# A change to a kernel

A Trainium2 kernel in Tile. Each change is traced through the code before it is run; then its result is given, and at the end why.

## The reference

~~~python
import numpy as np
import jax
import jax.numpy as jnp
def _softmax(x, axis=-1):
    return jax.nn.softmax(x, axis=axis)
def _gelu(x):
    return jax.nn.gelu(x, approximate=True)
def _silu(x):
    return jax.nn.silu(x)
def _sigmoid(x):
    return jax.nn.sigmoid(x)
def _layernorm(x, axis=-1, eps=1e-5):
    m = jnp.mean(x, axis=axis, keepdims=True)
    v = jnp.var(x, axis=axis, keepdims=True)
    return (x - m) / jnp.sqrt(v + eps)
def _scatter_add(tgt, idx, src, axis=0):
    return tgt.at[idx].add(src)
def _segment_sum(src, seg, n):
    return jax.ops.segment_sum(src, seg, n)
kernel_name = 'mk_adj_preln_d1_adj_1024_03d2e8'
def setup_inputs(seed: int = 0):
    np.random.seed(seed)
    _w = jnp.asarray
    def _rec_inputs():
        import jax
        import jax.numpy as jnp
        _gk = jax.random.key(seed)
        x = 7.22e-05 + 1 * jax.random.normal(jax.random.fold_in(_gk, 1), (3327, 1024), jnp.float32)
        _a = jax.random.bernoulli(jax.random.fold_in(_gk, 2), 0.00240457, (3327, 3327))
        _a = jnp.logical_or(_a, jnp.swapaxes(_a, -1, -2))
        _a = jnp.logical_or(_a, jnp.eye(3327, dtype=bool))
        adj = _a.astype(jnp.int32)
        return x, adj
    x, adj = _rec_inputs()
    def _L0_gnn_setup():
        import jax, jax.numpy as jnp
        import numpy as np
        N, D, O = (8192, 1024, 1024)
        key = jax.random.key(seed)
        ks = jax.random.split(key, 6)
        s = 1.0 / np.sqrt(D)
        x = jax.random.normal(ks[0], (N, D), dtype=jnp.float32)
        adj = jax.random.randint(ks[1], (N, N), 0, 2, dtype=jnp.int32)
        Wf = jax.random.normal(ks[2], (D, D), dtype=jnp.float32) * s
        Wg = jax.random.normal(ks[3], (D, D), dtype=jnp.float32) * s
        W = jax.random.normal(ks[4], (D, O), dtype=jnp.float32) * s
        bf = jnp.zeros((D,), dtype=jnp.float32)
        bg = jnp.zeros((D,), dtype=jnp.float32)
        bW = jnp.zeros((O,), dtype=jnp.float32)
        return {'x': x, 'adj': adj, 'Wf': Wf, 'bf': bf, 'Wg': Wg, 'bg': bg, 'W': W, 'bW': bW}
    _L0_gnn_all = _L0_gnn_setup()
    _L0_gnn_in = {k: v for k, v in _L0_gnn_all.items() if k in ('Wf', 'bf', 'Wg', 'bg', 'W', 'bW', )}
    del _L0_gnn_all
    return {
        "x": x,
        "adj": adj,
        "L0_gnn_Wf": _L0_gnn_in["Wf"],
        "L0_gnn_bf": _L0_gnn_in["bf"],
        "L0_gnn_Wg": _L0_gnn_in["Wg"],
        "L0_gnn_bg": _L0_gnn_in["bg"],
        "L0_gnn_W": _L0_gnn_in["W"],
        "L0_gnn_bW": _L0_gnn_in["bW"],
    }
def reference(x, adj, L0_gnn_Wf, L0_gnn_bf, L0_gnn_Wg, L0_gnn_bg, L0_gnn_W, L0_gnn_bW):
    import jax
    import jax.numpy as jnp
    def _L0_gnn_ref(x, adj, Wf, bf, Wg, bg, W, bW):
        import jax, jax.numpy as jnp
        import numpy as np
        N, D, O = (8192, 1024, 1024)
        NEG = jnp.float32(-9000000000000000.0)
        f = x @ Wf + bf
        g = x @ Wg + bg
        e = jax.nn.relu(f @ g.T)
        scores = jnp.where(adj > 0, e, NEG)
        attention = jax.nn.softmax(scores, axis=1)
        x_W = x @ W + bW
        return attention @ x_W
    h = jnp.maximum(_layernorm(x, axis=-1), 0.0)
    x = x + _L0_gnn_ref(h, adj, L0_gnn_Wf, L0_gnn_bf, L0_gnn_Wg, L0_gnn_bg, L0_gnn_W, L0_gnn_bW)
    return x
~~~

## The kernel

This version passes the check below.

~~~python
from contextlib import ExitStack
import concourse.bass as bass
import concourse.tile as tile
from concourse import mybir
from concourse.masks import make_identity, make_lower_triangular, make_upper_triangular
from concourse._compat import with_exitstack
FP = mybir.dt.float32
I32 = mybir.dt.int32
AF = mybir.ActivationFunctionType
ALU = mybir.AluOpType
AX = mybir.AxisListType
PSUM = bass.MemoryType.PSUM
DRAM = bass.MemoryType.DRAM
NEG = -9000000000000000.0
BIG = 3.0e38
EPS = 1e-5
BF = mybir.dt.bfloat16
SEG = 16
KM = 40
KL = 24
MORE = 2
NBIN = 48
CAPS = [37, 25, 23, 22, 21, 21, 20, 20, 19, 19, 18, 18, 17, 17, 17, 16, 16, 15, 15, 15, 14, 14, 13, 13, 12, 11]
ORDER = [24, *range(24), 25]
ONE_CHUNK = 16
AHEAD = 3
LAG = 4
@with_exitstack
def dense_path(
    ctx: ExitStack,
    tc: tile.TileContext,
    x: bass.AP,
    adj: bass.AP,
    Wf: bass.AP,
    bf: bass.AP,
    Wg: bass.AP,
    bg: bass.AP,
    W: bass.AP,
    bW: bass.AP,
    out: bass.AP,
):
    nc = tc.nc
    N, D = x.shape
    O = W.shape[1]
    P = 128
    CB = 512
    KD = D // P
    NT = (N + P - 1) // P
    NB = (N + CB - 1) // CB
    TPB = CB // P
    OH = O // CB
    R = 2
    def rows(t):
        return min(P, N - t * P)
    def cols(b):
        return min(CB, N - b * CB)
    const = ctx.enter_context(tc.tile_pool(name="const", bufs=1))
    big = ctx.enter_context(tc.tile_pool(name="big", bufs=1))
    dram = ctx.enter_context(tc.tile_pool(name="dram", bufs=1, space=DRAM))
    ident = const.tile([P, P], FP, name="ident")
    make_identity(nc, ident)
    eps = const.tile([P, 1], FP, name="eps")
    nc.gpsimd.memset(eps, EPS)
    bf_sb = const.tile([P, KD], FP, name="bf_sb")
    bg_sb = const.tile([P, KD], FP, name="bg_sb")
    T = [big.tile([P, KD, cols(b)], FP, name=f"T{b}") for b in range(NB)]
    xw_d = [dram.tile([rows(t), O], FP, name=f"xw_d{t}") for t in range(NT)]
    fT_d = [dram.tile([P, KD, rows(t)], FP, name=f"fT_d{t}") for t in range(NT)]
    with tc.tile_pool(name="weights", bufs=2) as wpool:
        def load_weight(w, name):
            w_sb = wpool.tile([P, KD, w.shape[1]], FP, tag="w", name=name)
            for k in range(KD):
                nc.gpsimd.dma_start(w_sb[:, k, :], w[k * P : (k + 1) * P, :])
            return w_sb
        with tc.tile_pool(name="ln", bufs=3) as ln, tc.tile_pool(name="lnc", bufs=1) as lnc, tc.tile_pool(
            name="p_tr", bufs=3, space=PSUM
        ) as p_tr, tc.tile_pool(name="p_xw", bufs=4, space=PSUM) as p_xw:
            bW_sb = lnc.tile([P, O], FP, name="bW_sb")
            def normed_T(t):
                n = rows(t)
                xt = ln.tile([P, D], FP, name="xt")
                nc.sync.dma_start(xt[:n], x[t * P : t * P + n, :])
                st = ln.tile([P, D // CB, 6], FP, name="st")
                for c in range(D // CB):
                    nc.vector.bn_stats(st[:n, c, :], xt[:n, c * CB : (c + 1) * CB])
                mv = ln.tile([P, 2], FP, name="mv")
                nc.vector.bn_aggr(mv[:n], st[:n])
                rstd = ln.tile([P, 1], FP, name="rstd")
                nc.scalar.activation(rstd[:n], mv[:n, 1:2], AF.Sqrt, bias=eps[:n])
                nc.vector.reciprocal(rstd[:n], rstd[:n])
                nc.vector.tensor_scalar(
                    xt[:n], xt[:n], mv[:n, 0:1], rstd[:n], op0=ALU.subtract, op1=ALU.mult
                )
                b, c0 = t // TPB, (t % TPB) * P
                for k0 in range(0, KD, 4):
                    ps = p_tr.tile([P, 4, P], FP, name="ps_tr")
                    for k in range(4):
                        nc.tensor.transpose(
                            ps[:, k, :n], xt[:n, (k0 + k) * P : (k0 + k + 1) * P], ident[:n, :n]
                        )
                    nc.scalar.activation(T[b][:, k0 : k0 + 4, c0 : c0 + n], ps[:, :, :n], AF.Relu)
            def xw_rows(t):
                n = rows(t)
                b, c0 = t // TPB, (t % TPB) * P
                xw = ln.tile([P, O], FP, name="xw")
                for o in range(OH):
                    ps = p_xw.tile([P, CB], FP, name="ps_xw")
                    for k in range(KD):
                        nc.tensor.matmul(
                            ps[:n],
                            T[b][:, k, c0 : c0 + n],
                            W_sb[:, k, o * CB : (o + 1) * CB],
                            start=(k == 0),
                            stop=(k == KD - 1),
                        )
                    nc.vector.tensor_add(
                        xw[:n, o * CB : (o + 1) * CB], ps[:n], bW_sb[:n, o * CB : (o + 1) * CB]
                    )
                nc.sync.dma_start(xw_d[t], xw[:n])
            W_sb = load_weight(W, "W_sb")
            nc.gpsimd.dma_start(bW_sb, bass.AP(tensor=bW.tensor, offset=bW.offset, ap=[[0, P], [1, O]]))
            nc.gpsimd.dma_start(bf_sb, bf.rearrange("(k p) -> p k", p=P))
            nc.gpsimd.dma_start(bg_sb, bg.rearrange("(k p) -> p k", p=P))
            Wf_sb = load_weight(Wf, "Wf_sb")
            normed_T(0)
            for t in range(NT):
                if t + 1 < NT:
                    normed_T(t + 1)
                xw_rows(t)
        with tc.tile_pool(name="stage", bufs=2) as stage, tc.tile_pool(
            name="p_fg", bufs=8, space=PSUM
        ) as p_fg:
            def project_T(b, w_sb, bias):
                n = cols(b)
                s = stage.tile([P, KD, CB], FP, name="s")
                for d in range(KD):
                    ps = p_fg.tile([P, CB], FP, name="ps_fg")
                    for k in range(KD):
                        nc.tensor.matmul(
                            ps[:, :n],
                            w_sb[:, k, d * P : (d + 1) * P],
                            T[b][:, k, :],
                            start=(k == 0),
                            stop=(k == KD - 1),
                        )
                    nc.scalar.activation(s[:, d, :n], ps[:, :n], AF.Identity, bias=bias[:, d : d + 1])
                return s
            for b in range(NB):
                s = project_T(b, Wf_sb, bf_sb)
                for t in range(b * TPB, min(NT, (b + 1) * TPB)):
                    c0 = (t % TPB) * P
                    nc.sync.dma_start(fT_d[t], s[:, :, c0 : c0 + rows(t)])
            Wg_sb = load_weight(Wg, "Wg_sb")
            for b in range(NB):
                s = project_T(b, Wg_sb, bg_sb)
                nc.vector.tensor_copy(T[b], s[:, :, : cols(b)])
    fpool = ctx.enter_context(tc.tile_pool(name="fT", bufs=2))
    spool = ctx.enter_context(tc.tile_pool(name="scores", bufs=2))
    ptpool = ctx.enter_context(tc.tile_pool(name="PT", bufs=1))
    apool = ctx.enter_context(tc.tile_pool(name="adj", bufs=3))
    mpool = ctx.enter_context(tc.tile_pool(name="limit", bufs=2))
    xwpool = ctx.enter_context(tc.tile_pool(name="xw", bufs=4))
    opool = ctx.enter_context(tc.tile_pool(name="res", bufs=2))
    small = ctx.enter_context(tc.tile_pool(name="small", bufs=4))
    p_s = ctx.enter_context(tc.tile_pool(name="p_s", bufs=2, space=PSUM))
    p_t = ctx.enter_context(tc.tile_pool(name="p_t", bufs=2, space=PSUM))
    p_o = ctx.enter_context(tc.tile_pool(name="p_o", bufs=1, space=PSUM))
    def attention(t):
        n = rows(t)
        fT = fpool.tile([P, KD, P], FP, name="fT")
        nc.sync.dma_start(fT[:, :, :n], fT_d[t])
        S = spool.tile([P, N], FP, name="S")
        mx = small.tile([P, NB], FP, name="mx")
        for b in range(NB):
            w = cols(b)
            a = apool.tile([P, CB], I32, name="a")
            nc.gpsimd.dma_start(a[:n, :w], adj[t * P : t * P + n, b * CB : b * CB + w])
            lim = mpool.tile([P, CB], FP, name="lim")
            nc.vector.tensor_scalar(lim[:n, :w], a[:n, :w], 0.0, BIG, op0=ALU.is_gt, op1=ALU.mult)
            nc.vector.tensor_scalar(lim[:n, :w], lim[:n, :w], NEG, None, op0=ALU.add)
            ps = p_s.tile([P, CB], FP, name="ps_s")
            for k in range(KD):
                nc.tensor.matmul(
                    ps[:n, :w], fT[:, k, :n], T[b][:, k, :], start=(k == 0), stop=(k == KD - 1)
                )
            sb = S[:n, b * CB : b * CB + w]
            nc.vector.scalar_tensor_tensor(sb, ps[:n, :w], 0.0, lim[:n, :w], op0=ALU.max, op1=ALU.min)
            nc.vector.tensor_reduce(mx[:n, b : b + 1], sb, AX.X, ALU.max)
        nmx = small.tile([P, 1], FP, name="nmx")
        nc.vector.tensor_reduce(nmx[:n], mx[:n], AX.X, ALU.max, negate=True)
        rs = small.tile([P, 1], FP, name="rs")
        nc.scalar.activation(S[:n], S[:n], AF.Exp, bias=nmx[:n], accum_out=rs[:n])
        nc.vector.reciprocal(rs[:n], rs[:n])
        return S, rs
    def transpose(t, S, PT):
        n = rows(t)
        c0 = (t % R) * P
        for g, j0 in enumerate(range(0, NT, 4)):
            js = range(j0, min(NT, j0 + 4))
            ps = p_t.tile([P, 4, P], FP, name="ps_t")
            for j in js:
                nc.tensor.transpose(
                    ps[: rows(j), j - j0, :n], S[:n, j * P : j * P + rows(j)], ident[:n, :n]
                )
            full = sum(rows(j) == P for j in js)
            for m, i0, i1 in ((P, 0, full), (rows(js[-1]), full, len(js))):
                if i1 > i0:
                    to, of = PT[:m, j0 + i0 : j0 + i1, c0 : c0 + n], ps[:m, i0:i1, :n]
                    if g % 2:
                        nc.scalar.copy(to, of)
                    else:
                        nc.vector.tensor_copy(to, of)
    def output(ts, PT, rss):
        acc = {
            (t, o): p_o.tile([P, CB], FP, name=f"acc{t % R}_{o}") for t in ts for o in range(OH)
        }
        for j in range(NT):
            m = rows(j)
            xw = xwpool.tile([P, O], FP, name="xw2")
            nc.sync.dma_start(xw[:m], xw_d[j])
            for t in ts:
                n = rows(t)
                c0 = (t % R) * P
                for o in range(OH):
                    nc.tensor.matmul(
                        acc[t, o][:n],
                        PT[:m, j, c0 : c0 + n],
                        xw[:m, o * CB : (o + 1) * CB],
                        start=(j == 0),
                        stop=(j == NT - 1),
                    )
        for t in ts:
            n = rows(t)
            r = opool.tile([P, O], FP, name="r")
            nc.gpsimd.dma_start(r[:n], x[t * P : t * P + n, :])
            for o in range(OH):
                ro = r[:n, o * CB : (o + 1) * CB]
                nc.vector.scalar_tensor_tensor(
                    ro, acc[t, o][:n], rss[t][:n], ro, op0=ALU.mult, op1=ALU.add
                )
            nc.gpsimd.dma_start(out[t * P : t * P + n, :], r[:n])
    S, rss = {}, {}
    PT = None
    for t in range(NT + 1):
        if t < NT:
            S[t], rss[t] = attention(t)
        if t:
            u = t - 1
            if u % R == 0:
                PT = ptpool.tile([P, NT, R * P], FP, name="PT")
            transpose(u, S[u], PT)
            if u % R == R - 1 or u == NT - 1:
                output(range(u - u % R, u + 1), PT, rss)
@with_exitstack
def edge_path(ctx: ExitStack, tc: tile.TileContext, x, adj, Wf, bf, Wg, bg, W, bW, out, flag):
    nc = tc.nc
    N, D = x.shape
    O = W.shape[1]
    P = 128
    CB = 512
    KD = D // P
    QB = 342
    QW = 3 * QB
    NT = (N + P - 1) // P
    OH = O // CB
    SW = -(-N // SEG)
    PW = KL + 1
    def rows(t):
        return min(P, N - t * P)
    def pieces(t):
        n = rows(t)
        m = n - n % 16
        return [(0, m), (m, n - m)] if 0 < m < n else [(0, n)]
    const = ctx.enter_context(tc.tile_pool(name="const", bufs=1))
    wts = ctx.enter_context(tc.tile_pool(name="wts", bufs=1))
    dram = ctx.enter_context(tc.tile_pool(name="dram", bufs=1, space=DRAM))
    hd = dram.tile([N, D], FP, name="hd")
    pd = dram.tile([N, PW], I32, name="pd")
    cd = dram.tile([N, SEG * 8], FP, name="cd")
    ident = const.tile([P, P], FP, name="ident")
    make_identity(nc, ident)
    iotak = const.tile([P, KM], FP, name="iotak")
    nc.gpsimd.iota(iotak, pattern=[[1, KM]], base=0, channel_multiplier=0, allow_small_or_imprecise_dtypes=True)
    bads = const.tile([P, 3], FP, name="bads")
    nc.gpsimd.memset(bads, 0.0)
    perm = const.tile([P, NT], I32, name="perm")
    final = const.tile([P, 1], I32, name="final")
    A_sb = wts.tile([P, KD, QW], FP, name="A_sb")
    vb = wts.tile([P, QW], FP, name="vb")
    with ExitStack() as part1:
        pool1 = lambda name, bufs, **kw: part1.enter_context(tc.tile_pool(name=name, bufs=bufs, **kw))
        c1 = pool1("c1", 1)
        wrow = pool1("wrow", 2)
        wT = pool1("wT", 2)
        ln = pool1("ln", 6)
        lnj = pool1("lnj", 1)
        kpool = pool1("key", 5)
        cpool = pool1("cand", 2)
        candp = pool1("candp", 4)
        p_tr = pool1("p_tr", 2, space=PSUM)
        p_mm = pool1("p_mm", 4, space=PSUM)
        p_c = pool1("p_c", 1, space=PSUM)
        eps = c1.tile([P, 1], FP, name="eps")
        nc.gpsimd.memset(eps, EPS)
        HW = SEG // 2 * SW
        iotaj = c1.tile([P, HW], FP, name="iotaj")
        nc.gpsimd.iota(iotaj, pattern=[[1, HW]], base=1, channel_multiplier=0, allow_small_or_imprecise_dtypes=True)
        iotap = c1.tile([P, P], FP, name="iotap")
        nc.gpsimd.iota(iotap, pattern=[[1, P]], base=0, channel_multiplier=0, allow_small_or_imprecise_dtypes=True)
        held = p_c.tile([P, NBIN + KL + SEG * 8], FP, name="held")
        iotad, lst, pos = held[:, :NBIN], held[:, NBIN : NBIN + KL], held[:, NBIN + KL :]
        nc.vector.tensor_copy(iotad, iotap[:, :NBIN])
        part = c1.tile([P, 1], FP, name="part_no")
        nc.gpsimd.iota(part, pattern=[[0, 1]], base=0, channel_multiplier=1, allow_small_or_imprecise_dtypes=True)
        tri = c1.tile([P, P], BF, name="tri")
        make_upper_triangular(nc, tri, val=1.0, diag=False)
        low = c1.tile([P, P], BF, name="low")
        make_lower_triangular(nc, low, val=1.0, diag=True)
        onesd = c1.tile([P, NBIN], FP, name="onesd")
        nc.gpsimd.memset(onesd, 1.0)
        pay = c1.tile([P, NT, PW], I32, name="pay")
        deg = pay.bitcast(FP)[:, :, KL]
        half = c1.tile([P, 1], FP, name="half")
        cnt = c1.tile([P, NT], FP, name="cnt")
        rp = c1.tile([P, NT], FP, name="rp")
        oh = c1.tile([P, NT, NBIN], BF, name="oh")
        nc.gpsimd.memset(deg, 1.0)
        nc.gpsimd.memset(cnt, 1.0)
        nc.gpsimd.memset(rp, float(P * 2 * NT))
        nc.gpsimd.memset(oh[:, NT - 1, :], 0.0)
        pre = p_c.tile([P, NBIN], FP, name="pre")
        rs, xs, stats, cands = {}, {}, {}, {}
        def load(t):
            n = rows(t)
            r = rs[t] = kpool.tile([P, N], FP, name="r")
            xt = xs[t] = ln.tile([P, D], FP, name="xt")
            for b, m in pieces(t):
                nc.sync.dma_start(r.bitcast(I32)[b : b + m], adj[t * P + b : t * P + b + m, :])
            for b, m in pieces(t):
                nc.sync.dma_start(xt[b : b + m], x[t * P + b : t * P + b + m, :])
        def degrees(t):
            n, r = rows(t), rs[t]
            a = r.bitcast(I32)
            for i, (b, e) in enumerate([(0, HW), (HW, N)] if t >= NT - 2 else [(0, N)]):
                to = deg[:n, t : t + 1] if not i else half[:n]
                nc.scalar.activation(r[:n, b:e], a[:n, b:e], AF.Sign, accum_out=to)
                if i:
                    nc.scalar.activation(deg[:n, t : t + 1], deg[:n, t : t + 1], AF.Identity, bias=half[:n])
        def keys(t):
            n, r = rows(t), rs[t]
            for b, e in ((0, HW), (HW, N)):
                nc.gpsimd.tensor_mul(r[:n, b:e], r[:n, b:e], iotaj[:n, : e - b])
        def measured(t):
            n, xt = rows(t), xs[t]
            stats[t] = ln.tile([P, 1], FP, name="nmr"), ln.tile([P, 1], FP, name="rstd")
            if t % 2:
                st = lnj.tile([P, D // CB, 6], FP, name="st")
                for c in range(D // CB):
                    nc.vector.bn_stats(st[:n, c, :], xt[:n, c * CB : (c + 1) * CB])
                xs[t, 0] = mv = ln.tile([P, 2], FP, name="mv")
                nc.vector.bn_aggr(mv[:n], st[:n])
        def rooted(t):
            n, xt = rows(t), xs[t]
            nmr, rstd = stats[t]
            if t % 2:
                mv = xs[t, 0]
                nc.scalar.activation(nmr[:n], mv[:n, 0:1], AF.Copy, scale=-1.0)
                nc.scalar.activation(rstd[:n], mv[:n, 1:2], AF.Sqrt, bias=eps[:n])
            else:
                sums = lnj.tile([P, 2], FP, name="sums")
                j = lnj.tile([P, D], BF, name="lnj")
                nc.scalar.activation(j[:n], xt[:n], AF.Copy, accum_out=sums[:n, 0:1])
                nc.scalar.activation(nmr[:n], sums[:n, 0:1], AF.Copy, scale=-1.0 / D)
                j = lnj.tile([P, D], BF, name="lnj")
                nc.scalar.activation(j[:n], xt[:n], AF.Square, bias=nmr[:n], accum_out=sums[:n, 1:2])
                nc.scalar.activation(rstd[:n], sums[:n, 1:2], AF.Sqrt, bias=eps[:n], scale=1.0 / D)
        def inverted(t):
            rstd = stats[t][1]
            nc.vector.reciprocal(rstd[: rows(t)], rstd[: rows(t)])
        def scaled(t):
            n, xt = rows(t), xs[t]
            nmr, rstd = stats[t]
            nc.scalar.activation(nmr[:n], nmr[:n], AF.Copy, scale=rstd[:n])
            nc.scalar.activation(xt[:n], xt[:n], AF.Relu, bias=nmr[:n], scale=rstd[:n])
            for b, m in pieces(t):
                nc.scalar.dma_start(hd[t * P + b : t * P + b + m, :], xt[b : b + m])
        def left(t):
            for b, m in pieces(t):
                nc.scalar.dma_start(cd[t * P + b : t * P + b + m, :], cands[t][b : b + m])
        def edges(t):
            n, r = rows(t), rs[t]
            cand = cands[t] = candp.tile([P, SEG * 8], FP, name="cand")
            for s in range(SEG):
                nc.vector.max(cand[:n, s * 8 : s * 8 + 8], r[:n, s * SW : min(N, (s + 1) * SW)])
            nc.vector.tensor_scalar(
                pos[:n], cand[:n], 0.0, None, op0=ALU.is_gt, op1=ALU.add, accum_out=cnt[:n, t : t + 1]
            )
            upper = slice(SEG // 2 * 8, None)
            nc.vector.scalar_tensor_tensor(
                cand[:n, upper], pos[:n, upper], float(HW), cand[:n, upper], op0=ALU.mult, op1=ALU.add
            )
            for i in range(0, KL, 8):
                nc.vector.max(lst[:n, i : i + 8], cand[:n])
                if i + 8 < KL:
                    nc.vector.match_replace(cand[:n], lst[:n, i : i + 8], cand[:n], 0.0)
            nc.vector.tensor_scalar(pay[:n, t, :KL], lst[:n], 1.0, -1.0, op0=ALU.max, op1=ALU.add)
            nc.vector.tensor_scalar(oh[:n, t, :], iotad[:n], deg[:n, t : t + 1], None, op0=ALU.is_equal)
        def counted(t):
            n = rows(t)
            nc.tensor.matmul(pre, tri, oh[:, t, :], start=(t == 0), stop=False, skip_group_check=True)
            hit = cpool.tile([P, NBIN], FP, name="hit")
            nc.vector.scalar_tensor_tensor(
                hit[:n], pre[:n], 1.0, oh[:n, t, :], op0=ALU.mult, op1=ALU.mult, accum_out=rp[:n, t : t + 1]
            )
            nc.tensor.matmul(pre, low, oh[:, t, :], start=False, stop=(t == NT - 1), skip_group_check=True)
        def store_lists(t0, t1):
            full = min(t1, N // P)
            if full > t0:
                nc.scalar.dma_start(
                    pd[t0 * P : full * P, :].rearrange("(t p) k -> p t k", p=P), pay[:, t0:full, :]
                )
            if t1 > full:
                for b, m in pieces(full):
                    nc.scalar.dma_start(pd[full * P + b : full * P + b + m, :], pay[b : b + m, full, :])
        WgT = c1.tile([P, KD, QW], FP, name="WgT")
        bfT = c1.tile([P, KD], FP, name="bfT")
        bgT = c1.tile([P, KD], FP, name="bgT")
        nc.gpsimd.memset(WgT[:, :, D:], 0.0)
        nc.gpsimd.dma_start(bfT, bf.rearrange("(k p) -> p k", p=P))
        nc.gpsimd.dma_start(bgT, bg.rearrange("(k p) -> p k", p=P))
        nc.gpsimd.tensor_copy(WgT[:, :, D], bgT)
        emptied = []
        def empty(which):
            for e in [e for e in emptied if which(e)]:
                emptied.remove(e)
                e[2]()
        def transposed(t, to, wr):
            for g in range(0, KD, 4):
                ps = p_tr.tile([P, 4, P], FP, name="ps_tr")
                for k in range(4):
                    nc.tensor.transpose(ps[:, k, :], wr[:, (g + k) * P : (g + k + 1) * P], ident)
                emptied.append((t, to, lambda g=g, ps=ps: nc.scalar.copy(to[:, g : g + 4, :], ps)))
        def making_A():
            WfTs = {}
            def load_Wf(t, c):
                WfTs[c] = WfT = wT.tile([P, KD, P], FP, name="WfT")
                if c == KD:
                    nc.scalar.copy(WfT, bfT[:, :, None].to_broadcast([P, KD, P]))
                    return
                wr = wrow.tile([P, D], FP, name="wr")
                nc.sync.dma_start(wr, Wf[c * P : (c + 1) * P, :])
                transposed(t, WfT, wr)
            def product(t, c, o):
                empty(lambda e: e[1] is WfTs[c])
                ps = p_mm.tile([P, CB], FP, name="ps_A")
                for k in range(KD):
                    nc.tensor.matmul(
                        ps[:, :QB], WfTs[c][:, k, :], WgT[:, k, o : o + QB], start=(k == 0), stop=(k == KD - 1)
                    )
                to = A_sb[:, c, o : o + QB] if c < KD else vb[:, o : o + QB]
                emptied.append((t + 1, ps, lambda: nc.scalar.copy(to, ps[:, :QB])))
            load_Wf((yield), 0)
            for c in range(KD + 1):
                product((yield), c, 0)
                product((yield), c, QB)
                if c < KD:
                    load_Wf((yield), c + 1)
                product((yield), c, 2 * QB)
        making, steps = making_A(), 0
        next(making)
        NSTEP, T0, T1 = 4 * (KD + 1), KD // 2, NT - 1
        for i in range(NT + 3):
            empty(lambda e: e[0] < i)
            if i < NT:
                load(i)
                if i < T0:
                    for c in (2 * i, 2 * i + 1):
                        wr = wrow.tile([P, D], FP, name="wr")
                        nc.sync.dma_start(wr, Wg[c * P : (c + 1) * P, :])
                        transposed(i, WgT[:, :, c * P : (c + 1) * P], wr)
                degrees(i)
                keys(i)
                measured(i)
            late = NT - 2
            if i - 3 < late and i >= 3:
                scaled(i - 3)
            if i >= NT:
                for t in range(late, NT) if i == NT else ():
                    inverted(t)
                    scaled(t)
            if i < NT and (i % 2 == 0 or i >= late):
                rooted(i)
            if i and (i - 1) % 2 and i - 1 < late:
                rooted(i - 1)
            if i and i <= NT:
                edges(i - 1)
                if i - 1 < late:
                    inverted(i - 1)
            if i >= 3:
                left(i - 3)
            if i > LAG and i <= NT:
                counted(i - 1 - LAG)
            if i >= 7 and i % 4 == 3:
                store_lists(i - 7, i - 3)
            while T0 <= i < T1 and steps * (T1 - T0) < NSTEP * (i + 1 - T0):
                try:
                    making.send(i)
                except StopIteration:
                    pass
                steps += 1
        for t in range(NT - LAG, NT):
            counted(t)
        store_lists(24, NT)
        caps = c1.tile([P, NT], FP, name="caps")
        for i, cap in enumerate(CAPS):
            nc.gpsimd.memset(caps[:, i : i + 1], float(cap))
        incl = c1.tile([P, NBIN], FP, name="incl")
        nc.vector.tensor_tensor_scan(incl, onesd, pre, 0.0, op0=ALU.mult, op1=ALU.add)
        nc.vector.tensor_scalar(incl, incl, -1.0, float(N), op0=ALU.mult, op1=ALU.add)
        above = kpool.tile([P, N], FP, name="r")[:, : NT * NBIN].rearrange("p (t d) -> p t d", d=NBIN)
        nc.vector.tensor_mul(above, oh, incl[:, None, :].to_broadcast([P, NT, NBIN]))
        rank = c1.tile([P, NT], FP, name="rank")
        nc.vector.tensor_reduce(rank, above, AX.X, ALU.add)
        ranki = c1.tile([P, NT], I32, name="ranki")
        nc.vector.tensor_add(ranki, rank, rp)
        lo = c1.tile([P, NT], I32, name="lo")
        nc.vector.tensor_scalar(lo, ranki, P - 1, None, op0=ALU.bitwise_and)
        hi = c1.tile([P, NT], I32, name="hi")
        nc.vector.tensor_scalar(hi, ranki, 7, None, op0=ALU.logical_shift_right)
        ohp = kpool.tile([P, N], FP, name="r").bitcast(BF)[:, : NT * P].rearrange("p (t d) -> p t d", d=P)
        nc.vector.tensor_tensor(
            ohp, lo[:, :, None].to_broadcast([P, NT, P]), iotap[:, None, :].to_broadcast([P, NT, P]), op=ALU.is_equal
        )
        ohs = c1.tile([P, NT, NT], BF, name="ohs")
        nc.vector.tensor_tensor(
            ohs, hi[:, :, None].to_broadcast([P, NT, NT]), iotap[:, None, :NT].to_broadcast([P, NT, NT]), op=ALU.is_equal
        )
        place = c1.tile([P, NT, 2, NT], BF, name="place")
        nc.vector.tensor_tensor(
            place[:, :, 0, :], ohs, iotap[:, :NT, None].to_broadcast([P, NT, NT]), op=ALU.mult
        )
        nc.vector.tensor_scalar(place[:, :, 1, :], ohs, part, None, op0=ALU.mult)
        ps = p_mm.tile([P, CB], FP, name="ps_A")
        for t in range(NT):
            nc.tensor.matmul(
                ps[:, : 2 * NT], ohp[:, t, :], place[:, t, :, :].rearrange("p a s -> p (a s)"),
                start=(t == 0), stop=(t == NT - 1),
            )
        tens = c1.tile([P, NT], FP, name="tens")
        nc.vector.tensor_copy(tens, ps[:, NT : 2 * NT])
        nc.vector.scalar_tensor_tensor(tens, ps[:, :NT], float(P), tens, op0=ALU.mult, op1=ALU.add)
        nc.vector.tensor_scalar(perm, tens, float(N - 1), None, op0=ALU.min)
        over = c1.tile([P, 1], FP, name="over")
        nc.vector.tensor_scalar(over, part, float(rows(NT - 1)), float(N), op0=ALU.is_ge, op1=ALU.mult)
        nc.vector.tensor_tensor(final, perm[:, NT - 1 : NT], over, op=ALU.add)
        ne = c1.tile([P, NT], FP, name="ne")
        nc.vector.tensor_tensor(ne, deg, cnt, op=ALU.not_equal)
        nc.vector.tensor_reduce(bads[:, 0:1], ne, AX.X, ALU.max)
        nc.vector.tensor_scalar(ne, deg, 1.0, None, op0=ALU.is_lt)
        nc.vector.tensor_reduce(bads[:, 1:2], ne, AX.X, ALU.max)
        slots = c1.tile([P, NT, NT], BF, name="slots")
        nc.vector.tensor_tensor(slots, ohs, caps[:, None, :].to_broadcast([P, NT, NT]), op=ALU.mult)
        has = c1.tile([P, NT], FP, name="has")
        nc.vector.tensor_reduce(has, slots, AX.X, ALU.add)
        nc.vector.scalar_tensor_tensor(ne, has, 1.0, deg, op0=ALU.max, op1=ALU.is_lt)
        nc.vector.tensor_reduce(bads[:, 2:3], ne, AX.X, ALU.max)
    W_sb = ctx.enter_context(tc.tile_pool(name="W", bufs=1)).tile([P, KD, O], FP, name="W_sb")
    nc.sync.dma_start(W_sb, W.rearrange("(k p) o -> p k o", p=P))
    bWb = ctx.enter_context(tc.tile_pool(name="bW", bufs=1)).tile([P, O], FP, name="bWb")
    nc.sync.dma_start(bWb, bW[None, :].to_broadcast([P, O]))
    psp = ctx.enter_context(tc.tile_pool(name="ps", bufs=2))
    gpool = ctx.enter_context(tc.tile_pool(name="G", bufs=25))
    mpool = ctx.enter_context(tc.tile_pool(name="more", bufs=1))
    hpool = ctx.enter_context(tc.tile_pool(name="hp", bufs=1))
    qpool = ctx.enter_context(tc.tile_pool(name="q", bufs=2))
    hTpool = ctx.enter_context(tc.tile_pool(name="hT", bufs=1))
    yTpool = ctx.enter_context(tc.tile_pool(name="yT", bufs=1))
    xpool = ctx.enter_context(tc.tile_pool(name="xp", bufs=2))
    jpool = ctx.enter_context(tc.tile_pool(name="junk", bufs=1))
    small = ctx.enter_context(tc.tile_pool(name="small", bufs=2))
    p_q = ctx.enter_context(tc.tile_pool(name="p_q", bufs=2, space=PSUM))
    p_t = ctx.enter_context(tc.tile_pool(name="p_t", bufs=2, space=PSUM))
    p_y = ctx.enter_context(tc.tile_pool(name="p_y", bufs=1, space=PSUM))
    p_o = ctx.enter_context(tc.tile_pool(name="p_o", bufs=2, space=PSUM))
    def gather(to, table, idx, **kw):
        return nc.gpsimd.indirect_dma_start(
            out=to,
            out_offset=None,
            in_=table,
            in_offset=bass.IndirectOffsetOnAxis(ap=idx, axis=0),
            **kw,
        )
    def transposed2(to, of):
        for g in range(0, KD, 4):
            ps = p_t.tile([P, 4, P], FP, name="ps_t")
            for k in range(4):
                nc.tensor.transpose(ps[:, k, :], of[:, (g + k) * P : (g + k + 1) * P], ident)
            nc.scalar.copy(to[:, g : g + 4, :], ps)
    st = {}
    banks = {}
    def filled(pool, name, row, w, at):
        ps = pool.tile([P, CB], FP, name=name)
        if at < 2:
            nc.tensor.matmul(ps, ident, A_sb[:, 0, :CB], start=True, stop=True)
        o = at * w % row.shape[1]
        nc.scalar.copy(ps[:, :w], row[:, o : o + w])
        banks[name, at] = ps
    for at in range(2):
        filled(p_q, "ps_q", vb, QB, at)
        filled(p_o, "ps_o", bWb, CB, at)
    def prepare(s):
        e = st[s] = {}
        pi = psp.tile([P, PW], I32, name="pi")
        gather(pi, pd[:, :], perm[:, s : s + 1])
        hp = gpool.tile([P, D], FP, name="G") if s == ORDER[1] else hpool.tile([P, D], FP, name="hp")
        gather(hp, hd[:, :], perm[:, s : s + 1])
        hT = hTpool.tile([P, KD, P], FP, name="hT")
        transposed2(hT, hp)
        q = e["q"] = qpool.tile([P, QW], FP, name="q")
        for i, o in enumerate(range(0, QW, QB)):
            at = 3 * ORDER.index(s) + i
            ps = banks.pop(("ps_q", at))
            for k in range(KD):
                nc.tensor.matmul(
                    ps[:, :QB], hT[:, k, :], A_sb[:, k, o : o + QB], start=False, stop=(k == KD - 1),
                    skip_group_check=True,
                )
            nc.scalar.copy(q[:, o : o + QB], ps[:, :QB])
            if at + 2 < 3 * NT:
                filled(p_q, "ps_q", vb, QB, at + 2)
        df = pi.bitcast(FP)[:, KL : KL + 1]
        mask = e["mask"] = small.tile([P, KM], FP, name="mask")
        nc.vector.tensor_scalar(mask, iotak, df, NEG, op0=ALU.is_ge, op1=ALU.mult)
        e["sc"] = small.tile([P, KM], FP, name="sc")
        if s == NT - 1:
            e["x"] = gpool.tile([P, O], FP, name="G")
            gather(e["x"], x[:, :], perm[:, s : s + 1])
        e["edges"] = [pi[:, k : k + 1] for k in range(KL)]
        if s >= MORE:
            return
        ct = xpool.tile([P, O], FP, name="res")[:, : SEG * 8]
        gather(ct, cd[:, :], perm[:, s : s + 1])
        found = mpool.tile([P, KM - KL + 8], FP, name="found")
        for i in range(0, KM - KL + 8, 8):
            nc.vector.max(found[:, i : i + 8], ct)
            if i < KM - KL:
                nc.vector.match_replace(ct, found[:, i : i + 8], ct, 0.0)
        more = mpool.tile([P, KM - KL], I32, name="more")
        nc.vector.tensor_scalar(more, found[:, 8:], 1.0, -1.0, op0=ALU.max, op1=ALU.add)
        e["edges"] += [more[:, k : k + 1] for k in range(KM - KL)]
    G = {}
    def dot(s, k):
        e = st[s]
        g = G[s, k] = gpool.tile([P, D], FP, name="G")
        st["gathered"] = gather(g, hd[:, :], e["edges"][k])
        junk = jpool.tile([P, D], BF, name="junk")
        nc.vector.tensor_tensor_reduce(
            junk, g, e["q"][:, :D], 1.0, e["q"][:, D : D + 1], op0=ALU.mult, op1=ALU.add,
            accum_out=e["sc"][:, k : k + 1],
        )
    def dots_of_first(s, cap):
        e = st[s]
        for k in range(cap):
            G[s, k] = gpool.tile([P, D], FP, name="G")
            st["gathered"] = gather(G[s, k], hd[:, :], e["edges"][k])
        sums = mpool.tile([P, 3, cap], FP, name="sums")
        for i, o in enumerate(range(0, D, QB)):
            w = min(QB, D - o)
            for k in range(cap):
                junk = jpool.tile([P, D], BF, name="junk")
                nc.vector.tensor_tensor_reduce(
                    junk[:, :w], G[s, k][:, o : o + w], e["q"][:, o : o + w], 1.0,
                    e["q"][:, D : D + 1] if o + w == D else 0.0, op0=ALU.mult, op1=ALU.add,
                    accum_out=sums[:, i, k : k + 1],
                )
        nc.vector.tensor_reduce(e["sc"][:, :cap], sums.rearrange("p c k -> p k c"), AX.X, ALU.add)
    def softmax(s, k0, k1, last):
        e = st[s]
        sc = e["sc"][:, k0:k1]
        nc.vector.scalar_tensor_tensor(sc, sc, 0.0, e["mask"][:, k0:k1], op0=ALU.max, op1=ALU.add)
        nm = small.tile([P, 1], FP, name="nm")
        nc.vector.tensor_reduce(nm, sc, AX.X, ALU.max, negate=True)
        if k0:
            nc.vector.tensor_tensor(nm, nm, e["nm"], op=ALU.min)
        l = small.tile([P, 1], FP, name="l")
        nc.scalar.activation(sc, sc, AF.Exp, bias=nm, accum_out=l)
        if k0:
            al = small.tile([P, 1], FP, name="al")
            nc.scalar.activation(al, e["nm"], AF.Exp, bias=nm, scale=-1.0)
            nc.vector.scalar_tensor_tensor(l, e["l"], al, l, op0=ALU.mult, op1=ALU.add)
        if last:
            rs = small.tile([P, 1], FP, name="rs")
            nc.vector.reciprocal(rs, l)
            if k0:
                nc.vector.tensor_tensor(al, al, rs, op=ALU.mult)
            nc.vector.tensor_scalar(sc, sc, rs, None, op0=ALU.mult)
        if k0:
            nc.scalar.activation(e["y"], e["y"], AF.Copy, scale=al)
        e["nm"], e["l"] = nm, l
    def on_tensor(s, k0, k1):
        m = min(max(0, CAPS[s] - 12), k1 - k0 - 2) if s != ORDER[0] else (k1 - k0) // 2
        ks = range(max(k0, 1), k1)
        return [k for i, k in enumerate(ks) if (i + 1) * m // len(ks) > i * m // len(ks)]
    def sum_transposed(e, g, first, last):
        if first:
            e["yT"] = p_y.tile([P, KD, P], FP, name="yT_ps")
        for c in range(KD):
            nc.tensor.matmul(
                e["yT"][:, c, :], g[:, c * P : (c + 1) * P], ident, is_transpose=True,
                start=(first and c % 4 == 0), stop=(last and c % 4 == 3), skip_group_check=True,
            )
    def combine(s, k0, k1, last):
        e = st[s]
        if not k0:
            e["y"] = G[s, 0]
        y = e["y"]
        e["first"] = True
        pe = on_tensor(s, k0, k1) if last else []
        for k in range(k0, k1):
            p = e["sc"][:, k : k + 1]
            g = G[s, k]
            if k in pe:
                nc.scalar.activation(g, g, AF.Copy, scale=p)
                sum_transposed(e, g, e["first"], False)
                e["first"] = False
            elif k == 0:
                nc.scalar.activation(y, y, AF.Copy, scale=p)
            else:
                nc.vector.scalar_tensor_tensor(y, g, p, y, op0=ALU.mult, op1=ALU.add)
    def project(s):
        e = st[s]
        yT = yTpool.tile([P, KD, P], FP, name="yT")
        sum_transposed(e, e["y"], e["first"], True)
        for g in range(0, KD, 4):
            nc.scalar.copy(yT[:, g : g + 4, :], e["yT"][:, g : g + 4, :])
        r = e["r"] = xpool.tile([P, O], FP, name="res")
        for o in range(OH):
            at = OH * ORDER.index(s) + o
            ps = banks.pop(("ps_o", at))
            for k in range(KD):
                nc.tensor.matmul(
                    ps, yT[:, k, :], W_sb[:, k, o * CB : (o + 1) * CB], start=False, stop=(k == KD - 1),
                    skip_group_check=True,
                )
            if s == NT - 1:
                nc.vector.tensor_tensor(
                    r[:, o * CB : (o + 1) * CB], ps, e["x"][:, o * CB : (o + 1) * CB], op=ALU.add
                )
                continue
            nc.scalar.copy(r[:, o * CB : (o + 1) * CB], ps)
            if at + 2 < OH * NT:
                filled(p_o, "ps_o", bWb, CB, at + 2)
        if s < NT - 1:
            gather(r, x[:, :], perm[:, s : s + 1], compute_op=ALU.add)
    def finish(s):
        with tc.issue_after(st["gathered"].ins):
            ins = nc.gpsimd.indirect_dma_start(
                out=out[:, :],
                out_offset=bass.IndirectOffsetOnAxis(ap=perm[:, s : s + 1] if s < N // P else final, axis=0),
                in_=st[s]["r"],
                in_offset=None,
                bounds_check=None if s < N // P else N - 1,
                oob_is_err=s < N // P,
            )
        tc.declare_no_dep(ins.ins, group="results", reason="other rows")
        tc.add_to_no_dep_group("results", ins.ins)
    def failed():
        worst = small.tile([P, 1], FP, name="bad")
        nc.vector.tensor_reduce(worst, bads, AX.X, ALU.max)
        onesf = small.tile([P, 1], FP, name="onesf")
        nc.vector.memset(onesf, 1.0)
        ps = p_t.tile([P, 4, P], FP, name="ps_t")[:, 0, :]
        nc.tensor.matmul(ps[0:1, 0:1], worst, onesf, start=True, stop=True)
        nc.vector.tensor_copy(flag[0:1, 0:1], ps[0:1, 0:1])
        return nc.values_load(flag[0:1, 0:1], min_val=0, max_val=1 << 20)
    units = []
    for s in ORDER:
        cap = CAPS[s]
        half = (cap + 1) // 2
        units += [(s, 0, half), (s, half, cap)] if cap > ONE_CHUNK else [(s, 0, cap)]
    done = set()
    def dots(s, ks):
        for k in ks:
            if (s, k) not in done:
                done.add((s, k))
                dot(s, k)
    prepare(ORDER[0])
    prepare(ORDER[1])
    dots_of_first(ORDER[0], CAPS[ORDER[0]])
    done.update((ORDER[0], k) for k in range(CAPS[ORDER[0]]))
    for i, (s, k0, k1) in enumerate(units):
        last = k1 == CAPS[s]
        at = ORDER.index(s)
        dots(s, range(k0, k1))
        softmax(s, k0, k1, last)
        if i + 1 < len(units):
            s2, a, b = units[i + 1]
            dots(s2, range(a, min(b, a + AHEAD)))
        if last and at:
            finish(ORDER[at - 1])
        combine(s, k0, k1, last)
        if last:
            project(s)
            if at + 2 < NT:
                prepare(ORDER[at + 2])
            if at + 2 == NT - 1:
                bad = failed()
    finish(ORDER[-1])
    return bad
def kernel_body(tc: tile.TileContext, x, adj, Wf, bf, Wg, bg, W, bW, out):
    nc = tc.nc
    with tc.tile_pool(name="flag", bufs=1) as fpool:
        flag = fpool.tile([1, 1], I32, name="flag")
        bad = edge_path(tc, x, adj, Wf, bf, Wg, bg, W, bW, out, flag)
        with tc.If(bad > 0):
            dense_path(tc, x, adj, Wf, bf, Wg, bg, W, bW, out)
_INS = [
    "x", "adj", "L0_gnn_Wf", "L0_gnn_bf", "L0_gnn_Wg", "L0_gnn_bg", "L0_gnn_W", "L0_gnn_bW",
]
def kernel(**inputs):
    import numpy as _np
    import concourse.bacc as _bacc
    import concourse.tile as _tile
    from concourse import mybir as _mybir
    from concourse.bass_utils import run_bass_kernel_spmd as _run
    nc = _bacc.Bacc("TRN2", target_bir_lowering=False, num_devices=1)
    arrays, args = {}, []
    for name in _INS:
        a = _np.ascontiguousarray(inputs[name])
        arrays[f"in_{name}_dram"] = a
        args.append(nc.dram_tensor(f"in_{name}_dram", a.shape, _mybir.dt.from_np(a.dtype), kind="ExternalInput").ap())
    x = arrays["in_x_dram"]
    args.append(nc.dram_tensor("out_0_dram", x.shape, _mybir.dt.from_np(x.dtype), kind="ExternalOutput").ap())
    with _tile.TileContext(nc) as tc:
        kernel_body(tc, *args)
    r = _run(nc, [arrays], core_ids=[0])
    return r.results[0]["out_0_dram"]
~~~

## The check

Each version is built for the chip and then run in the instruction-level simulator with its race detector on. The run must end, and the outputs must be finite and agree with the reference within bounds. A version can fail by a data race, a semaphore race, a deadlock, NaN or inf, wrong values, a read of memory that it has not written, or a refusal by the build. The simulator fills memory that was never written with NaN and refuses most reads of bytes that still belong to an earlier tile. Tile gives a tile its slot at its first write; tiles of one tag take their slots in the order in which the code first writes them, while other ready work may be reordered; a deadlock over slots is found when the kernel is built.

## Change 1, to the kernel above

~~~diff
--- before.py
+++ after.py
@@ -307,8 +307,11 @@
         nc.gpsimd.iota(iotaj, pattern=[[1, HW]], base=1, channel_multiplier=0, allow_small_or_imprecise_dtypes=True)
         iotap = c1.tile([P, P], FP, name="iotap")
         nc.gpsimd.iota(iotap, pattern=[[1, P]], base=0, channel_multiplier=0, allow_small_or_imprecise_dtypes=True)
-        held = p_c.tile([P, NBIN + KL + SEG * 8], FP, name="held")
-        iotad, lst, pos = held[:, :NBIN], held[:, NBIN : NBIN + KL], held[:, NBIN + KL :]
+        SL = (SEG - 1) * SW
+        held = p_c.tile([P, NBIN + KL + SEG * 8 + N - SL], FP, name="held")
+        iotad, lst, pos = held[:, :NBIN], held[:, NBIN : NBIN + KL], held[:, NBIN + KL : NBIN + KL + SEG * 8]
+        iotal = held[:, NBIN + KL + SEG * 8 :]
+        nc.vector.tensor_copy(iotal, iotaj[:, SL - HW : N - HW])
         nc.vector.tensor_copy(iotad, iotap[:, :NBIN])
         part = c1.tile([P, 1], FP, name="part_no")
         nc.gpsimd.iota(part, pattern=[[0, 1]], base=0, channel_multiplier=1, allow_small_or_imprecise_dtypes=True)
@@ -348,7 +351,7 @@
                     nc.scalar.activation(deg[:n, t : t + 1], deg[:n, t : t + 1], AF.Identity, bias=half[:n])
         def keys(t):
             n, r = rows(t), rs[t]
-            for b, e in ((0, HW), (HW, N)):
+            for b, e in ((0, HW), (HW, SL)):
                 nc.gpsimd.tensor_mul(r[:n, b:e], r[:n, b:e], iotaj[:n, : e - b])
         def measured(t):
             n, xt = rows(t), xs[t]
@@ -390,6 +393,7 @@
         def edges(t):
             n, r = rows(t), rs[t]
             cand = cands[t] = candp.tile([P, SEG * 8], FP, name="cand")
+            nc.vector.tensor_mul(r[:n, SL:], r[:n, SL:], iotal[:n])
             for s in range(SEG):
                 nc.vector.max(cand[:n, s * 8 : s * 8 + 8], r[:n, s * SW : min(N, (s + 1) * SW)])
             nc.vector.tensor_scalar(
@@ -468,16 +472,15 @@
                 product((yield), c, 2 * QB)
         making, steps = making_A(), 0
         next(making)
-        NSTEP, T0, T1 = 4 * (KD + 1), KD // 2, NT - 1
+        NSTEP, T0, T1 = 4 * (KD + 1), KD, NT + 2
         for i in range(NT + 3):
             empty(lambda e: e[0] < i)
             if i < NT:
                 load(i)
-                if i < T0:
-                    for c in (2 * i, 2 * i + 1):
-                        wr = wrow.tile([P, D], FP, name="wr")
-                        nc.sync.dma_start(wr, Wg[c * P : (c + 1) * P, :])
-                        transposed(i, WgT[:, :, c * P : (c + 1) * P], wr)
+                if i < KD:
+                    wr = wrow.tile([P, D], FP, name="wr")
+                    nc.sync.dma_start(wr, Wg[i * P : (i + 1) * P, :])
+                    transposed(i, WgT[:, :, i * P : (i + 1) * P], wr)
                 degrees(i)
                 keys(i)
                 measured(i)
~~~

### Trace

1. The hunks in order.
   - Hunk 1: `held` widens by `N - SL` columns. `pos` gets an explicit end. The new `iotal` is a PSUM slice filled from `iotaj` by VectorE.
   - Hunk 2: the second GpSimd multiply in `keys` stops at `SL` instead of `N`.
   - Hunk 3: `edges` gains a VectorE `tensor_mul` of `r[:n, SL:]` by `iotal`.
   - Hunk 4: `T0, T1` go from `KD // 2, NT - 1` to `KD, NT + 2`. `Wg` is loaded one row block per trip for 8 trips instead of two per trip for 4.

2. Numbers. N = 3327, so NT = 26 and the last tile has 127 rows. SW = 208, HW = 1664, SL = 15 × 208 = 3120, N − SL = 207. `held` is 48 + 24 + 128 + 207 = 407 fp32 columns, or 1628 bytes, which is below the 2 KiB bank. `p_c` still holds `held` and `pre` in one bank each. With `p_tr` 2 and `p_mm` 4 the total is 8 banks, unchanged.

3. Does `iotal` carry the right keys? `iotaj` has 1664 columns holding 1..1664. The slice `SL - HW : N - HW` is 1456:1663, which is 207 wide and inside the tile. Column 3120 gets 1457, exactly what `iotaj[:n, : e - b]` gave it before. The `iota` that writes `iotaj` stands two lines above, and Tile orders the GpSimd write before the VectorE copy. All 128 partitions are written.

4. Is the new multiply legal? `nc.vector.tensor_mul(r[:n, SL:], r[:n, SL:], iotal[:n])` has one SBUF input, one PSUM input and an SBUF output. The Trainium skill's PSUM page allows VectorE at most one tensor input from PSUM; this has exactly one. Everything is fp32 and both shapes are [n, 207].

5. Can `held` suffer a bank conflict? `iotad`, `lst`, `pos` and `iotal` are written and read only by `nc.vector` lines; `pre` is a separate tile. No second engine enters that bank.

6. Is every column of `r` multiplied once? GpSimd covers 0:1664 and 1664:3120 (1456 columns of `iotaj`). VectorE covers 3120:3327 before the sixteenth `nc.vector.max` reads 3120:3327. `degrees(t)` runs one trip earlier, and ACT's Sign write precedes both multiplies by tracked dependencies. Coverage is exact.

7. `Wg` trips. At trip 0, one `wr` is loaded and two `ps_tr` tiles are queued in `emptied` with mark 0. At trip 1, `empty(lambda e: e[0] < i)` copies them out. At trip 7 the last block is queued with mark 7, and trip 8 begins by copying it. `WgT` columns 0..1023 are therefore written before the first product of trip 8, and columns 1024 and 1025 come from the memset and the `bgT` copy. `ps_tr` has two slots and now two tiles a trip, so pressure falls.

8. Step counting. T1 − T0 = 20 and NSTEP = 36. The generator has one load, then 9 × 3 products and 8 more loads: 36 sends, the last of which raises StopIteration after its product has been emitted. At trip 8 the condition `steps * 20 < 36` admits 2 steps: the load of block 0 and its first product. That product first runs `empty(lambda e: e[1] is WfTs[c])`, so `WfT` is filled before its matmuls. At trip 17, 36 × 10 = 360 gives a total of 18 steps. At trip 26, 36 × 19 = 684 gives 35. At trip 27, 35 × 20 = 700 < 720 admits the 36th. All 36 are sent.

9. Are all the products copied out? `product` ends with `emptied.append((t + 1, ps, lambda: nc.scalar.copy(to, ps[:, :QB])))`, where t is the sent i. The copy is emitted only by `empty`, whose trip form needs `e[0] < i`. For products sent at trip 26 the mark is 27, and trip 28 copies them because 27 < 28. For the one sent at trip 27 the mark is 28. Trip 28 tests 28 < 28, which is false. The loop is `range(NT + 3)` = 0..28, so there is no trip 29.

10. Could another call flush that entry? The only other `empty` call is inside `product`, matching `e[1] is WfTs[c]`; this entry's second field is `ps`, and no product follows. After the loop come `counted`, `store_lists` and the ranking code, with no `empty`. In the passing version the last send was at trip 24 with mark 25, copied at trip 26. The new T1 removes that margin, and the copy is never emitted.

11. Which bytes are lost? Step 36 is `product((yield), c, 2 * QB)` with c = 8 = KD, so `to` is `vb[:, 684:1026]`. Thirds 0 and 1 of `vb` are copied: steps 34 and 35 are sent no later than trip 26. No other line writes `vb`. `A_sb` is complete.

12. Who reads the missing third? `filled(p_q, "ps_q", vb, QB, at)` with at = 0 and 1 reads columns 0 and 342 onward. In `prepare(ORDER[0])`, the first loop trip has at = 0 and calls `filled` with at + 2 = 2, so o = 2 × 342 % 1026 = 684. `nc.scalar.copy(ps[:, :w], row[:, o : o + w])` therefore reads `vb[:, 684:1026]`, which was never written. `vb` sits in `wts`, opened early and held throughout, so these bytes are not left from a closed part1 pool; they hold the NaN fill. From there the NaN would enter `q[:, 684:]` and the scores.

13. Remaining places. The uncopied `ps_A` slot is released after its matmuls, so the later `ps_A` tile gets a slot and no slot cycle follows. No semaphore is hand-written in the change.

14. Weighing. The keys split is sound. The widened schedule drops the final copy into `vb` on every schedule, with no dependence on timing. The first thing met is the ScalarE read of never-written SBUF in `prepare`; NaN in `q` is its consequence. The forecast is a failure by a read of unwritten memory, with a NaN report as the nearest alternative label.

Verdict before the run: it reads memory that it has not written, or goes out of bounds (chance of passing: 3 in 100).

### Result

The version read memory that it had not written, or went out of bounds.

~~~text
RuntimeError: Attempt to read data for sbuf tensor vb_82 (id: 13) accessed memory that's uninitialized
~~~

## Trying a fix

Steps 9 to 12 found this fault: `vb_82` in the message is `vb`, whose last third, columns 684 to 1025, never receives its queued copy. A repair can emit whatever remains in `emptied` after the loop; a flush there does so and keeps `T1` at `NT + 2`.

~~~diff
--- before.py
+++ after.py
@@ -512,4 +512,5 @@
                     pass
                 steps += 1
+        empty(lambda e: True)
         for t in range(NT - LAG, NT):
             counted(t)
~~~

The flush emits the one remaining entry, marked 28, so all of `vb` is written before `filled` reads it. It adds no tile. Its `ps_A` slot is freed by a ScalarE copy that waits only for the last product, so the ranking `ps_A` should still get one of four slots. A second fault may hide in the moved key multiply, since the run stopped before values were compared, but its columns and constants match. Chance of passing: 93 in 100.

The patched version passed the check.

The run confirms that emitting the leftover copy closes the refused read; the moved key multiply and the later window passed only together with it, and the patched version was not run on a chip. The flush cures the fault and gives up no part of the change. `T1` at `NT + 1` would be another place: the last send then falls at trip 26, mark 27, flushed at trip 28, for one trip less of the window.

## Why change 1 failed

The rule that decides the case is that a `nc.scalar.copy` from never-written SBUF is refused; it comes from the check and the message, and the missing write comes from the code. Before the change, four trips lay between the last send and the end of the loop.

On a chip (not run) whatever bytes SBUF held there would seed a third of `q` and, unless they happened to equal the missing products, corrupt the scores; `bads` does not test them.

The trace in hindsight. The forecast was right, by the right cause. Steps 8 and 9 decided it, and step 12 followed it to the read; these hold.

Two asides of the trace are false, and nothing rests on them. Step 3 puts the `iota` of `iotaj` two lines above, where it stands seven lines above the copy into `iotal`. Step 14 calls the schedule widened, where its window moves later and goes from 21 trips to 20. Recounted: 407 columns of `held` are 1628 bytes; 1 load, 27 products and 8 loads make 36 sends; the passing kernel's last send falls at trip 24.

The first result settles that the read is refused before any NaN check on the output. The patched version keeps the keys split, the wider `held` and the later schedule, and its pass shows that together they are sound in the simulator. No step rested on a left-out line or a guess.

To carry over. When a change moves the last trip at which work is queued for a later flush, compute the last item's mark and check that a flush that accepts this mark still runs before its result is read.
